# A change to a kernel

A Trainium2 kernel in raw Bass. Each change is traced through the code before it is run; then its result is given, and at the end why.

## The inputs

From the reference program:

~~~python
kernel_name = 'mk_gps_d1_gnn_r8_305a37'
~~~

The reference program's inputs, by name, type and shape:

~~~text
x: float32 [12500, 256]
src: int32 [200000]
dst: int32 [200000]
L0_gnn_weight: float32 [256, 256]
L0_gnn_attn_l: float32 [4, 64]
L0_gnn_attn_r: float32 [4, 64]
L0_mix_Wq: float32 [256, 256]
L0_mix_Wk: float32 [256, 256]
L0_mix_Wv: float32 [256, 256]
L0_mix_Wm: float32 [256, 256]
L0_mix_W1: float32 [512, 512]
L0_mix_W2: float32 [512, 256]
L0_mix_g1: float32 [256]
L0_mix_b1: float32 [256]
L0_mix_g2: float32 [256]
L0_mix_b2: float32 [256]
L0_ffn_sW1: float32 [256, 256]
L0_ffn_sb1: float32 [256]
L0_ffn_sW2: float32 [256, 128]
L0_ffn_sb2: float32 [128]
L0_ffn_sW3: float32 [128, 256]
L0_ffn_sb3: float32 [256]
L0_ffn_eW1: float32 [4, 256, 128]
L0_ffn_eb1: float32 [4, 128]
L0_ffn_eW2: float32 [4, 128, 64]
L0_ffn_eb2: float32 [4, 64]
L0_ffn_eW3: float32 [4, 64, 256]
L0_ffn_eb3: float32 [4, 256]
L0_ffn_gW: float32 [256, 4]
L0_ffn_gb: float32 [4]
~~~

## The kernel

This version passes the check below. Parts that the changes do not touch are left out, as marked.

~~~python
from contextlib import ExitStack
import concourse.bass as bass
from concourse import mybir
F32 = mybir.dt.float32
F32R = mybir.dt.float32r
I32 = mybir.dt.int32
ALU = mybir.AluOpType
ACT = mybir.ActivationFunctionType
AXX = mybir.AxisListType.X
N_NODES = 12500
C = 256
HEADS, HEAD_CH = 4, 64
MIX_HEADS, MIX_CH = 8, 32
EXPERTS, TOPK = 4, 2
LN_EPS, ATT_EPS = 1e-5, 1e-6
P = 128
R = 125
T = 4
GR = R * T
NG = N_NODES // GR
CK = C // P
BANK = 512
XT_W = C + HEADS
XA_W = XT_W + HEADS
KX_W = C + 2
QUAD = 32
SPRAY = 112
PARTS = (0, 8, 16)
LAST_E1, LAST_OUT, END_OUT, S2_BANK = (6, 2, 3, 4), (6, 7, 2, 3), (0, 1, 6, 7), 7
W_AT, W_TOTAL = {}, 0
for _name, _chunks, _cols in (("Wq", 2, 256), ("W1", 4, 512), ("W2", 4, 256), ("sW1", 2, 256), ("sW2", 2, 128),
                              ("sW3", 1, 256), ("eW1", 8, 128), ("eW3", 2, 256)):
    W_AT[_name] = (W_TOTAL, _cols)
    W_TOTAL += _chunks * _cols
SEMAPHORES = (
    "base", "den", "den_rows", "dx", "e1_mm", "e1_relu", "e2_hi", "e2_lo", "e2_mm", "e2_relu", "e2g",
    "g_hi", "g_split", "gate_rows", "gates", "gath0", "gath1", "gb", "gnn", "gw", "h_lo", "h_mm", "h_relu", "hb_mm", "ident", "lg", "lg_mm", "lt_mm",
    "idx0", "idx1", "k_exp", "kden", "k_hi", "k_mm", "k_split", "kf", "kvT", "kv_mm", "kx", "kxT", "kxs", "kxt_mm", "mT",
    "mT_hi", "m_mm", "m_norm", "masks", "mt", "mv_m", "mv_x1", "mv_y", "mv_z", "out", "out_mm", "p1_act",
    "p1_dve", "p1_pe", "p1_pool", "q", "q_den", "q_exp", "q_min", "q_mm", "qz", "qz_hi", "rs_m", "rs_x1", "rs_y",
    "rs_z", "s1_lo", "s1_mm", "s1_relu", "s2_lo", "s2_mm", "s2_relu", "scaleT", "scale_t", "soft_exp", "soft_sub",
    "st0", "st1", "t", "tab0", "tab1", "tables", "top_exp", "w2", "w2_mean", "w_first", "w_hi", "w_later", "w_lo",
    "w_split1", "xT_free", "xl0", "xl1", "xo0", "xo1", "x0", "x1", "x1T", "x1T_hi", "x1t", "x_split", "xmid", "xn1", "xr_hi",
    "xr_ones", "t_out", "t_s1", "t_s2", "xt_mm", "xts", "y", "y0", "y1", "zT", "zf", "z_hi", "z_norm", "zeroed", "zt",
)
FIRST_LOADS, LATER_LOADS = 4, 27
def gps_layer(nc, A):
    ctx = ExitStack()
    with ctx:
        def sb(name, shape, dt=F32, stack=ctx):
            return stack.enter_context(nc.sbuf_tensor(name, shape, dt))
        S = {name: ctx.enter_context(nc.semaphore("s_" + name)) for name in SEMAPHORES}
        def due(count):
            return not isinstance(count, int) or count > 0
# ... lines 55 to 67 left out
        ident = sb("ident", [P, P])
        w_hi = sb("w_hi", [P, W_TOTAL], F32R)
        w_lo = sb("w_lo", [P, W_TOTAL], F32R)
        out_bias = sb("out_bias", [P, C], F32R)
        gate_sel = sb("gate_sel", [P, 2, P], F32R)
        gate_w = sb("gate_w", [P, CK, QUAD])
        second_w = sb("second_w", [P, EXPERTS, HEAD_CH])
# ... lines 75 to 80 left out
        e1_bias = sb("e1_bias", [P, EXPERTS])
        s2_bias = sb("s2_bias", [P, 1])
        e2_bias = sb("e2_bias", [P, 2])
        beats = sb("beats", [R, EXPERTS, 2, EXPERTS])
        neg_half = sb("neg_half", [R, T])
        eps = sb("eps", [R, T])
        scale_rows = sb("scale_rows", [R, T, QUAD])
# ... lines 88 to 110 left out
        low_rows = sb("low_rows", [P, QUAD + 1])
# ... lines 112 to 129 left out
        gw_raw = sb("gw_raw", [P, CK, EXPERTS], stack=ctx1)
# ... lines 131 to 143 left out
        base = sb("base", [R, T, C])
        xmid = [sb(f"xmid{n}", [R, T, C]) for n in range(2)]
        scaleT = sb("scaleT", [P, GR], F32R)
# ... lines 147 to 149 left out
        kden = sb("kden", [P, CK, QUAD])
# ... lines 151 to 156 left out
        h_hi = sb("h_hi", [P, 4, GR], F32R)
        h_lo = sb("h_lo", [P, 4, GR], F32R)
# ... lines 159 to 162 left out
        e1 = sb("e1", [P, EXPERTS, GR])
        s2_hi = sb("s2_hi", [P, GR], F32R)
        s2_lo = sb("s2_lo", [P, GR], F32R)
        relu = [sb(f"relu{n}", [P, 2, GR]) for n in range(3)]
        gb_bc = sb("gb_bc", [R, EXPERTS])
# ... lines 168 to 172 left out
        cmpb = sb("cmpb", [R, T, EXPERTS, 2, EXPERTS])
        rank = sb("rank", [R, T, EXPERTS])
        top_e = sb("top_e", [R, T, EXPERTS])
        top_s = sb("top_s", [R, T])
        top_hi = sb("top_hi", [R, T, EXPERTS], F32R)
        gnn = sb("gnn", [R, T, HEAD_CH])
        psum = ctx.enter_context(nc.psum_tensor("psum", [P, 8, BANK], F32))
        def colT(b, n=None):
            return psum[:, b, 0:GR] if n is None else psum[:, b:b + n, 0:GR]
        def rowt(b, j):
            return psum[0:R, b + j // 2, (j % 2) * C:(j % 2 + 1) * C]
        def rows4(b):
            return psum[0:R, b:b + 2, :].rearrange("p b (j n) -> p (b j) n", j=2)
        def wslice(t, name, chunk, lo=0, n=None):
            at, cols = W_AT[name]
            at += chunk * cols + lo
            return t[:, at:at + (cols if n is None else n)]
        def split_mm(pe, out, w, x, first, last):
            (wh, wl), (xh, xl) = w, x
            pe.matmul(out, wh, xh, start=first, stop=False)
            pe.matmul(out, wh, xl, start=False, stop=False)
            return pe.matmul(out, wl, xh, start=False, stop=last)
        block = ctx.enter_context(nc.Block())
        def steps(eng, step, first, last):
            turns = (last - first) // 2
            with eng.Fori(first, first + 2 * turns, 2) as i:
                step(i, first % 2)
                step(i + 1, (first + 1) % 2)
            for i in range(first + 2 * turns, last):
# ... lines 202 to 225 left out
        def _(sp):
# ... lines 227 to 250 left out
            def load_weights(v):
# ... lines 252 to 262 left out
                elif v == 7:
                    load(wr("sW3", 1), rows_of("L0_ffn_sW3"))
                    load(wr("eW3", 2), A["L0_ffn_eW3"].rearrange("e g n -> (e g) n").rearrange(
# ... lines 266 to 287 left out
                elif v in (15, 16, 17):
                    at = PARTS[v - 15]
                    load(ob_raw[at:at + EXPERTS, :], A["L0_ffn_eb3"])
                    load(ob_raw[at + EXPERTS:at + EXPERTS + 1, :], A["L0_ffn_sb3"].rearrange("(o n) -> o n", o=1))
# ... lines 292 to 352 left out
            for pair in range(2):
                cols = slice(2 * pair * C, 2 * (pair + 1) * C)
# ... lines 355 to 359 left out
        def _(pe):
            def transposes(src, b, done, norm=None, before=0):
                for j in range(T):
                    if norm is not None:
                        pe.wait_ge(S[norm], before + j + 1)
                    for c in range(CK):
                        last = pe.transpose(psum[:, b + c, j * R:(j + 1) * R], src[:, j, c * P:(c + 1) * P],
                                            ident[0:R, 0:R])
                last.then_inc(S[done], 1)
            def tile(t, c, j):
                return t[:, c, j * R:(j + 1) * R]
# ... lines 371 to 374 left out
            def p1_k(v, par):
# ... lines 376 to 378 left out
                for j in range(T):
                    for c in range(CK):
                        last = split_mm(pe, rowt(2, j), (tile(x1T_hi[par], c, j), tile(x1T_lo[par], c, j)),
                                        (wk_hi[:, c, :], wk_lo[:, c, :]), c == 0, c == CK - 1)
                last.then_inc(S["k_mm"], 1)
            def p1_table(v, par, pair):
                if due(2 * v + pair):
                    pe.wait_ge(S["xts"], 2 * v + pair)
                for j in (2 * pair, 2 * pair + 1):
                    for c in range(CK):
                        last = split_mm(pe, psum[0:R, 4 + j % 2, 0:XA_W],
# ... lines 390 to 392 left out
            def p1_kx(v, par, pair, first=False, last=False):
# ... lines 394 to 396 left out
                for j in (2 * pair, 2 * pair + 1):
                    for q in range(CK):
                        end = split_mm(pe, psum[:, 6 + q, 0:KX_W],
                                       (k_hi[par][:, j, q * P:(q + 1) * P], k_lo[par][:, j, q * P:(q + 1) * P]),
                                       (xr_hi[par][:, j, :], xr_lo[par][:, j, :]),
                                       first and j == 0, last and j == T - 1)
                if pair == 1:
                    end.then_inc(S["kx"], 1)
            def phase1(v, par, kx=True, more=True):
# ... lines 406 to 408 left out
                for pair in range(2):
                    p1_table(v, par, pair)
                    if kx:
                        p1_kx(v - 1, 1 - par, pair, first=isinstance(v, int) and v == 1)
            def hidden(name, chunk, o, b, x, n=CK):
                for c in range(n):
                    last = split_mm(pe, colT(b), (wslice(w_hi, name, chunk + c, o * P, P),
                                                  wslice(w_lo, name, chunk + c, o * P, P)),
# ... lines 417 to 423 left out
            def p2_den(i, bank=6):
                pe.wait_ge(S["q"], i + 1)
                for q in range(CK):
                    for j in range(T):
                        last = pe.matmul(psum[j * QUAD:(j + 1) * QUAD, bank, 0:R], kden[:, q, :], tile(qf, q, j),
                                         start=q == 0, stop=q == CK - 1)
                last.then_inc(S["den"], 1)
            def p2_expand(i, bank=6):
                pe.wait_ge(S["den_rows"], i + 1)
                for q in range(CK):
                    pe.matmul(colT(bank + q), den_sel[:, q, :], rdenT[:], start=True, stop=True).then_inc(S["dx"], 1)
            def p2_m(i):
                pe.wait_ge(S["qz"], i + 1)
                for j in range(T):
                    for q in range(CK):
                        last = split_mm(pe, rowt(6, j), (tile(z_hi, q, j), tile(z_lo, q, j)),
# ... lines 440 to 442 left out
            def w1_part(half, o, b, x):
                for c in range(CK):
                    k = 2 * half + c
                    last = split_mm(pe, colT(b), (wslice(w_hi, "W1", k, o * P, P), wslice(w_lo, "W1", k, o * P, P)),
                                    (x[0][:, c, :], x[1][:, c, :]), k == 0, k == 3)
                return last
            pe.wait_ge(S["ident"], 1)
# ... lines 450 to 456 left out
            for o in range(4):
                for c in range(CK):
                    last = pe.matmul(psum[:, 0, o:o + 1], wslice(w_raw, "W1", 2 + c, o * P, P), b1_col[:, c:c + 1],
                                     start=c == 0, stop=c == CK - 1)
            last.then_inc(S["hb_mm"], 1)
            pe.wait_ge(S["w_lo"], 1)
# ... lines 463 to 468 left out
            for c in range(CK):
                for q in range(CK):
                    last = pe.transpose(psum[:, 4 + c, q * P:(q + 1) * P], kx[:, q, c * P:(c + 1) * P], ident[:])
# ... lines 472 to 475 left out
            for q in range(CK):
                for c in range(CK):
                    last = pe.matmul(psum[:, 1, q * P:(q + 1) * P], wv[:, c, q * P:(q + 1) * P],
# ... lines 479 to 483 left out
            for q in range(CK):
                last = pe.matmul(psum[:, 5, q * C:(q + 1) * C], kvT[:, q, :], wm[:, q, :], start=True, stop=True)
            last.then_inc(S["p1_pe"], 1)
            def w2_pair(i, pair, c):
                if pair == 0:
                    if due(2 * i):
                        pe.wait_ge(S["h_lo"], 2 * i)
                if c:
                    if pair == 1:
                        pe.wait_ge(S["e1_relu"], 4 * (i - 2) + 1)
                    elif due(2 * (i - 1)):
                        pe.wait_ge(S["s1_relu"], 2 * (i - 1))
                for j in (2 * pair, 2 * pair + 1):
                    for k in range(4):
# ... lines 498 to 503 stand in the diff
                    e = 2 * q + m
                    last = pe.matmul(psum[m * HEAD_CH:(m + 1) * HEAD_CH, 2 + q, 0:GR], second_w[:, e, :], e1[:, e, :],
                                     start=True, stop=True)
                last.then_inc(S["e2_mm"], 1)
            def phase2(i, par, a=True, b=True, c=True, own_q=True):
                xT, mT, zT = (xT_hi[par], xT_lo[par]), (mT_hi, mT_lo), (z_hi, z_lo)
                xT_old = (xT_hi[1 - par], xT_lo[1 - par])
                def transpose_scales():
                    if due(i - 1):
                        pe.wait_ge(S["gate_rows"], i - 1)
                    pe.transpose(psum[:, 5, 0:R], flat(scale_rows), ident[0:R, 0:R]).then_inc(S["scale_t"], 1)
                def logits_of_z():
                    pe.wait_ge(S["zf"], i - 1)
                    for c in range(CK):
                        for j in range(T):
                            last = pe.matmul(psum[j * QUAD:(j + 1) * QUAD, 1, 0:R], gate_w[:, c, :], tile(zf, c, j),
# ... lines 520 to 542 left out
                if c:
# ... lines 544 to 548 left out
                    else:
                        if due(2 * (i - 2)):
                            pe.wait_ge(S["e2g"], 2 * (i - 2))
# ... lines 552 to 559 left out
                if c:
# ... lines 561 to 565 left out
                    for e in range(EXPERTS):
                        if e == 2:
                            pe.wait_ge(S["s1_relu"], 2 * (i - 2) + 1)
                            pe.transpose(psum[0:R, 5, 0:P], logitsT[:], ident[:]).then_inc(S["lt_mm"], 1)
                        hidden("eW1", 2 * e, 0, 1 + e, zT).then_inc(S["e1_mm"], 1)
# ... lines 571 to 579 left out
                if c:
                    if due(i - 1):
                        pe.wait_ge(S["s1_lo"], i - 1)
                    if due(4 * (i - 1)):
                        pe.wait_ge(S["e1_relu"], 4 * (i - 1))
# ... lines 585 to 587 left out
                    if due(i - 1):
                        pe.wait_ge(S["scaleT"], i - 1)
                    if due(i - 1):
                        pe.wait_ge(S["s2_relu"], i - 1)
                    for q in range(2):
                        last = pe.matmul(colT(4 + q), gate_sel[:, q, :], scaleT[:], start=True, stop=True)
                    last.then_inc(S["gb"], 1)
                if a:
                    p2_m(i)
                    if c:
                        if due(2 * (i - 1)):
                            pe.wait_ge(S["e2g"], 2 * (i - 1))
                        hidden_of_xn()
                if c:
                    if due(i - 1):
# ... lines 603 to 613 stand in the diff
                        for q in range(2):
                            last = split_mm(pe, out, (tile(h_hi, q, j), tile(h_lo, q, j)),
                                            (wslice(w_hi, "eW3", q), wslice(w_lo, "eW3", q)), False, q == 1)
                    last.then_inc(S["out_mm"], 1)
            def expert(e, bank):
                hidden("eW1", 2 * e, 0, bank, (z_hi, z_lo)).then_inc(S["e1_mm"], 1)
            def logits_and_s1(i):
                pe.wait_ge(S["zT"], i - 1)
                hidden("sW1", 0, 0, 5, (z_hi, z_lo)).then_inc(S["s1_mm"], 1)
                pe.wait_ge(S["zf"], i - 1)
                for c in range(CK):
                    for j in range(T):
                        last = pe.matmul(psum[j * QUAD:(j + 1) * QUAD, 1, 0:R], gate_w[:, c, :], tile(zf, c, j),
                                         start=c == 0, stop=c == CK - 1)
                last.then_inc(S["lg_mm"], 1)
                hidden("sW1", 0, 1, 0, (z_hi, z_lo)).then_inc(S["s1_mm"], 1)
            def turn_logits(i):
                pe.wait_ge(S["lg"], i - 1)
                pe.wait_ge(S["s1_relu"], 2 * (i - 2) + 1)
                pe.transpose(psum[0:R, 5, 0:P], logitsT[:], ident[:]).then_inc(S["lt_mm"], 1)
            def turn_gates(i):
                pe.wait_ge(S["gate_rows"], i - 1)
                pe.transpose(psum[:, 5, 0:R], flat(scale_rows), ident[0:R, 0:R]).then_inc(S["scale_t"], 1)
            def second_shared(bank):
                hidden("sW2", 0, 0, bank, (s1_hi, s1_lo)).then_inc(S["s2_mm"], 1)
            def spread_gates(i):
                pe.wait_ge(S["scaleT"], i - 1)
                pe.wait_ge(S["s2_relu"], i - 1)
                for q in range(2):
                    last = pe.matmul(colT(4 + q), gate_sel[:, q, :], scaleT[:], start=True, stop=True)
                last.then_inc(S["gb"], 1)
            def out_shared(i, banks, lows):
# ... lines 646 to 652 stand in the diff
                for q in range(2):
                    last = split_mm(pe, psum[0:R, banks[j], 0:C], (tile(h_hi, q, j), tile(h_lo, q, j)),
                                    (wslice(w_hi, "eW3", q), wslice(w_lo, "eW3", q)), False, q == 1)
                return last
            def last_turn():
                i, xT_old, mT = NG, (xT_hi[1 - NG % 2], xT_lo[1 - NG % 2]), (mT_hi, mT_lo)
                pe.wait_ge(S["y"], i - 1)
                transposes(row_n, 0, "mt", "m_norm", T * (i - 1))
                w1_part(0, 2, 6, xT_old)
                w1_part(0, 3, 7, xT_old)
                pe.wait_ge(S["mT"], i)
                for o in range(2):
                    w1_part(1, o, 4 + o, mT).then_inc(S["h_mm"], 1)
                transposes(row_z, 0, "zt", "z_norm", T * (i - 2))
                for o in range(2, 4):
# ... lines 668 to 675 left out
                pe.wait_ge(S["h_lo"], 2 * i)
                pe.wait_ge(S["s1_relu"], 2 * (i - 1))
                for pair in range(2):
                    for j in (2 * pair, 2 * pair + 1):
                        for k in range(4):
                            last = split_mm(pe, rowt(0, j), (tile(h_hi, k, j), tile(h_lo, k, j)),
                                            (wslice(w_hi, "W2", k), wslice(w_lo, "W2", k)), k == 0, k == 3)
# ... lines 683 to 692 left out
                pe.wait_ge(S["e2_lo"], i - 1)
# ... lines 694 to 699 left out
            def end_turn():
                i = NG + 1
                pe.wait_ge(S["e2g"], 2 * (i - 2))
# ... lines 703 to 705 left out
                for e in range(EXPERTS):
# ... lines 707 to 715 left out
                pe.wait_ge(S["e2_lo"], i - 1)
# ... lines 717 to 725 left out
            def turn1():
# ... lines 727 to 742 left out
                pe.wait_ge(S["h_lo"], 2)
                for pair in range(2):
                    for j in (2 * pair, 2 * pair + 1):
                        for k in range(4):
                            last = split_mm(pe, rowt(0, j), (tile(h_hi, k, j), tile(h_lo, k, j)),
                                            (wslice(w_hi, "W2", k), wslice(w_lo, "W2", k)), k == 0, k == 3)
# ... lines 749 to 758 left out
        def _(act):
# ... lines 760 to 770 left out
            def p1_copyT(v, par):
# ... lines 772 to 776 left out
                act.activation(x1T_hi[par][:], colT(0, 2), ACT.Copy).then_inc(S["x1T_hi"], 1)
            def phase1(v, par, more=2):
# ... lines 779 to 784 left out
                for pair in range(2):
# ... lines 786 to 789 left out
                    act.activation(als[par][:, 2 * pair:2 * pair + 2, :], psum[0:R, 4:6, XT_W:XA_W], ACT.Copy)
                    act.activation(xts[par][:, 2 * pair:2 * pair + 2, :], psum[0:R, 4:6, 0:XT_W],
                                   ACT.Copy).then_inc(S["xts"], 1)
# ... lines 793 to 801 left out
            for v in range(NG - 3, NG):
                phase1(v, v % 2, more=NG - 1 - v)
                if v == NG - 2:
                    act.wait_ge(S["w2_mean"], 1)
                    for k in range(4):
                        act.activation(wslice(w_hi, "W2", k), wslice(w_raw, "W2", k), ACT.Identity,
                                       bias=w2_nmean[:, k:k + 1])
                if v == NG - 1:
                    for c in range(CK):
                        act.activation(wslice(w_hi, "W1", 2 + c), wslice(w_raw, "W1", 2 + c), ACT.Identity,
                                       scale=g1_col[:, c:c + 1])
                lo, hi = plain_parts[v - (NG - 3)]
                act.activation(w_hi[:, lo:hi], w_raw[:, lo:hi], ACT.Copy).then_inc(S["w_hi"], 1)
            def p2_exp(i):
                act.wait_ge(S["q_min"], i + 1)
                act.activation(qf[:], qf[:], ACT.Exp).then_inc(S["q_exp"], 1)
            p2_exp(0)
            act.wait_ge(S["kxt_mm"], 1)
            act.activation(kxT[:], psum[:, 4:6, 0:C], ACT.Copy).then_inc(S["kxT"], 1)
            act.wait_ge(S["p1_pe"], 1)
            act.activation(g_hi[:], psum[:, 5, :].rearrange("p (q n) -> p q n", q=CK),
                           ACT.Copy).then_inc(S["g_hi"], 1)
            act.drain().then_inc(S["p1_act"], 1)
            def relu_split(out, hi, b, bias, count, mm, done):
                if due(count):
                    act.wait_ge(S[mm], count)
                act.activation(out, colT(b), ACT.Relu, bias=bias)
                act.activation(hi, colT(b), ACT.Relu, bias=bias).then_inc(S[done], 1)
            def copy_scales(i):
# ... lines 831 to 838 stand in the diff
                act.activation(e1[:, e, :], colT(bank), ACT.Relu, bias=e1_bias[:, e:e + 1]).then_inc(S["e1_relu"], 1)
            def soft_exp(i, a, c):
                act.wait_ge(S["soft_sub"], i + 1)
                part = slice(0 if c else 1, 2 if a else 1)
                act.activation(soft_e[:, part, :, :], soft[:, part, :, :], ACT.Exp).then_inc(S["soft_exp"], 1)
            def phase2(i, par, a=True, b=True, c=True, own_q=True):
                if b:
                    if due(i):
                        act.wait_ge(S["mt"], i)
                    act.activation(mT_hi[:], colT(0, 2), ACT.Copy).then_inc(S["mT_hi"], 1)
                if c:
                    if due(i - 1):
                        act.wait_ge(S["rs_z"], i - 1)
                    if due(i - 2):
                        act.wait_ge(S["zt"], i - 2)
                    normalize(row_z, lambda j: xmid[par][:, j, :], LZ, "z_norm")
                if b:
                    if due(i - 2):
                        act.wait_ge(S["e2_lo"], i - 2)
                for o in range(2):
                    if b:
                        relu_split(relu[0][:, o, :], h_hi[:, o, :], 4 + o, h_bias[:, o:o + 1],
                                   4 * (i - 1) + o + 1, "h_mm", "h_relu")
                    if c and o == 0:
                        if due(i - 1):
                            act.wait_ge(S["zt"], i - 1)
                        act.activation(z_hi[:], colT(0, 2), ACT.Copy).then_inc(S["z_hi"], 1)
                if c:
                    act.wait_ge(S["zT"], i - 1)
                    act.activation(zf[:], colT(0, 2), ACT.Copy).then_inc(S["zf"], 1)
                if b:
                    act.wait_ge(S["h_lo"], 2 * (i - 1))
                    for o in range(2, 4):
                        relu_split(relu[1][:, o - 2, :], h_hi[:, o, :], 4 + o, h_bias[:, o:o + 1],
                                   4 * (i - 1) + o + 1, "h_mm", "h_relu")
                if c:
                    if due(i - 2):
                        act.wait_ge(S["s2_lo"], i - 2)
                    for o in range(2):
                        relu_split(relu[2][:, o, :], s1_hi[:, o, :], 5 if o == 0 else 0, s1_bias[:, o:o + 1],
                                   2 * (i - 2) + o + 1, "s1_mm", "s1_relu")
                        if o == 0:
                            act.wait_ge(S["lg_mm"], i - 1)
                            act.activation(logitsT[:], psum[:, 1, 0:R], ACT.Copy).then_inc(S["lg"], 1)
                if a and own_q:
                    p2_exp(i)
                if c:
                    for e in range(EXPERTS):
# ... lines 887 to 894 left out
                if a:
                    for q in range(CK):
                        act.wait_ge(S["q_den"], 2 * i + q + 1)
                        act.activation(z_hi[:, q, :], qf[:, q, :], ACT.Copy).then_inc(S["qz_hi"], 1)
                if c:
                    if due(i - 1):
                        act.wait_ge(S["s1_lo"], i - 1)
                    relu_split(relu[2][:, 0, :], s2_hi[:], 4, s2_bias[:, 0:1], i - 1, "s2_mm", "s2_relu")
                    act.wait_ge(S["h_lo"], 2 * (i - 1) + 1)
                    for q in range(2):
                        if due(2 * (i - 2) + q + 1):
                            act.wait_ge(S["e2_mm"], 2 * (i - 2) + q + 1)
                        act.activation(relu[0][:, q, :], colT(2 + q), ACT.Relu,
                                       bias=e2_bias[:, q:q + 1]).then_inc(S["e2_relu"], 1)
                    for q in range(2):
                        if due(2 * (i - 2) + q + 1):
                            act.wait_ge(S["e2g"], 2 * (i - 2) + q + 1)
                        act.activation(h_hi[:, q, :], relu[0][:, q, :], ACT.Copy).then_inc(S["e2_hi"], 1)
                if a:
                    act.wait_ge(S["rs_m"], i + 1)
                    normalize(row_n, lambda j: rowt(6, j), LM, "m_norm")
                if a and not c:
                    soft_exp(i, a, c)
            def s1_and_logits(i):
                act.wait_ge(S["s2_lo"], NG - 2)
                if i > NG:
                    act.wait_ge(S["t_s2"], 1)
                for o in range(2):
                    relu_split(relu[2][:, o, :], s1_hi[:, o, :], 5 if o == 0 else 0, s1_bias[:, o:o + 1],
                               2 * (i - 2) + o + 1, "s1_mm", "s1_relu")
                    if o == 0:
                        act.wait_ge(S["lg_mm"], i - 1)
                        act.activation(logitsT[:], psum[:, 1, 0:R], ACT.Copy).then_inc(S["lg"], 1)
# ... lines 928 to 930 left out
            def second_shared(i):
                relu_split(relu[2][:, 0, :], s2_hi[:], S2_BANK, s2_bias[:, 0:1], i - 1, "s2_mm", "s2_relu")
            def second_experts(i):
                for q in range(2):
                    act.wait_ge(S["e2_mm"], 2 * (i - 2) + q + 1)
                    act.activation(relu[0][:, q, :], colT(2 + q), ACT.Relu,
                                   bias=e2_bias[:, q:q + 1]).then_inc(S["e2_relu"], 1)
                for q in range(2):
                    act.wait_ge(S["e2g"], 2 * (i - 2) + q + 1)
                    act.activation(h_hi[:, q, :], relu[0][:, q, :], ACT.Copy).then_inc(S["e2_hi"], 1)
            def last_turn():
                i, par = NG, NG % 2
                act.wait_ge(S["mt"], i)
                act.activation(mT_hi[:], colT(0, 2), ACT.Copy).then_inc(S["mT_hi"], 1)
# ... lines 945 to 947 left out
                act.wait_ge(S["e2_lo"], i - 2)
                for o in range(2):
                    relu_split(relu[0][:, o, :], h_hi[:, o, :], 4 + o, h_bias[:, o:o + 1],
                               4 * (i - 1) + o + 1, "h_mm", "h_relu")
                    if o == 0:
                        act.wait_ge(S["zt"], i - 1)
                        act.activation(z_hi[:], colT(0, 2), ACT.Copy).then_inc(S["z_hi"], 1)
                act.wait_ge(S["zT"], i - 1)
                act.activation(zf[:], colT(0, 2), ACT.Copy).then_inc(S["zf"], 1)
                act.wait_ge(S["h_lo"], 2 * (i - 1))
                for o in range(2, 4):
                    relu_split(relu[1][:, o - 2, :], h_hi[:, o, :], 4 + o, h_bias[:, o:o + 1],
# ... lines 960 to 970 left out
                act.wait_ge(S["h_lo"], 2 * i - 1)
                second_experts(i)
            def end_turn():
# ... lines 974 to 977 left out
                act.activation(z_hi[:], colT(0, 2), ACT.Copy).then_inc(S["z_hi"], 1)
                act.wait_ge(S["zT"], i - 1)
                act.activation(zf[:], colT(0, 2), ACT.Copy).then_inc(S["zf"], 1)
# ... lines 981 to 990 left out
                act.wait_ge(S["e2_lo"], i - 2)
                second_experts(i)
            def query_high(i):
                for q in range(CK):
                    act.wait_ge(S["q_den"], 2 * i + q + 1)
                    act.activation(z_hi[:, q, :], qf[:, q, :], ACT.Copy).then_inc(S["qz_hi"], 1)
            def message_rows(i):
                act.wait_ge(S["rs_m"], i + 1)
                normalize(row_n, lambda j: rowt(6, j), LM, "m_norm")
# ... lines 1000 to 1004 left out
            def turn1():
                act.wait_ge(S["mt"], 1)
                leave_phase1(act)
                act.activation(mT_hi[:], colT(0, 2), ACT.Copy).then_inc(S["mT_hi"], 1)
                for o in range(4):
                    relu_split(relu[o // 2][:, o % 2, :], h_hi[:, o, :], 4 + o, h_bias[:, o:o + 1], o + 1,
# ... lines 1011 to 1023 left out
        def _(dve):
# ... lines 1025 to 1044 left out
            for s in range(2):
                tt(attn_prod[:, s, :, :], wx_raw[:, :, 0:C],
                   attn_bc[:, s, :].unsqueeze(1).broadcast_to([P, CK, C]), ALU.mult)
# ... lines 1048 to 1059 left out
            def phase1(v, par, more=2):
# ... lines 1061 to 1071 left out
                stt(kf[par][:], rows4(2), 1.0, kf[par][:], ALU.add, ALU.max).then_inc(S["kf"], 1)
                if more >= 1:
                    p1_lowT(v + 1, 1 - par)
                dve.drain()
                dve.tensor_copy(k_hi[par][:], kf[par][:]).then_inc(S["k_hi"], 1)
            p1_stats(1, 1)
            p1_lowT(0, 0)
            phase1(0, 0)
            phase1(1, 1)
            steps(dve, phase1, 2, NG - 3)
            w2 = w_raw[:, W_AT["W2"][0]:W_AT["W2"][0] + 4 * C].rearrange("p (k n) -> p k n", k=4)
            per = MIX_HEADS // CK
            def small_constants():
                dve.memset(head_mask[:], 0.0)
                dve.drain()
# ... lines 1087 to 1097 stand in the diff
                dve.wait_ge(S["zeroed"], 1)
                dve.tensor_copy(gate_w[:, :, 0:EXPERTS], gw_raw[:])
# ... lines 1100 to 1105 stand in the diff
                       low_rows[:, at[0]:at[0] + per].unsqueeze(2).broadcast_to([P, per, MIX_CH]),
                       low_rows[:, at[1]:at[1] + per].unsqueeze(2).broadcast_to([P, per, MIX_CH]), ALU.add)
                dve.reduce_sum(low_rows[:, QUAD:QUAD + 1], low_rows[:, MIX_HEADS:2 * MIX_HEADS], AXX)
                dve.drain()
# ... lines 1110 to 1115 stand in the diff
                tt(w_lo[:, lo:hi], w_raw[:, lo:hi], w_hi[:, lo:hi], ALU.subtract).then_inc(S["w_lo"], 1)
                if n == 1:
                    for k in range(4):
                        stt(wslice(w_lo, "W2", k), wslice(w_raw, "W2", k), w2_nmean[:, k:k + 1],
                            wslice(w_hi, "W2", k), ALU.add, ALU.subtract)
            def feature_low(i, bank=6):
                dve.wait_ge(S["q_mm"], i + 1)
                if due(2 * i):
                    dve.wait_ge(S["qz_hi"], 2 * i)
                ts(qf[:], colT(bank, 2), 0.0, None, ALU.min).then_inc(S["q_min"], 1)
            def feature_high(i, bank=6):
                dve.wait_ge(S["q_exp"], i + 1)
                stt(qf[:], colT(bank, 2), 0.0, qf[:], ALU.max, ALU.add).then_inc(S["q"], 1)
            for v in range(NG - 3, NG):
                phase1(v, v % 2, more=NG - 1 - v)
# ... lines 1131 to 1135 left out
            dve.wait_ge(S["w_hi"], 3)
            for c in range(CK):
                stt(wslice(w_lo, "W1", 2 + c), wslice(w_raw, "W1", 2 + c), g1_col[:, c:c + 1],
                    wslice(w_hi, "W1", 2 + c), ALU.mult, ALU.subtract)
# ... lines 1140 to 1143 left out
            dve.tensor_copy(kx[:], psum[:, 6:8, 0:KX_W]).then_inc(S["kxs"], 1)
            dve.drain()
            for q in range(CK):
                at = kden[:, q, :].rearrange("p (d n) -> p d n", n=MIX_HEADS)[:, :, q * per:(q + 1) * per]
                last = ts(at, head_mask[:, 0:P:MIX_CH].unsqueeze(1).broadcast_to([P, QUAD // MIX_HEADS, per]),
# ... lines 1149 to 1151 left out
            dve.tensor_copy(h_bias[:], psum[:, 0, 0:4])
            def soft_chain_in(i, par, a, c):
                if a:
                    dve.wait_ge(S[f"gath{par}"], 8 * dma16(i, par))
                    tt(soft[:, 1, :, :], ag[par][:], xg[par][:, :, C:C + HEADS], ALU.add)
                    dve.drain()
                if c:
                    dve.wait_ge(S["lt_mm"], i - 1)
                    rows = psum[0:R, 5, 0:P].rearrange("p (j n) -> p j n", j=T)
                    tt(soft[:, 0, :, :], rows[:, :, 0:EXPERTS],
                       gb_bc[:].unsqueeze(1).broadcast_to([R, T, EXPERTS]), ALU.add)
# ... lines 1163 to 1168 left out
                tt(s, s, m.unsqueeze(3).broadcast_to(s.shape), ALU.subtract).then_inc(S["soft_sub"], 1)
            def soft_views(t, a, c):
                lo, hi = (0 if c else 1), (2 if a else 1)
                return t[:, lo:hi, :, :], soft_s[:, lo:hi, :]
            def soft_chain_out(i, a, c):
# ... lines 1174 to 1179 left out
                last = tt(s, s, m.unsqueeze(3).broadcast_to(s.shape), ALU.mult)
# ... lines 1181 to 1183 left out
            def compare(i):
                g = soft[:, 0, :, :]
                for n, op in enumerate((ALU.is_ge, ALU.is_gt)):
                    tt(cmpb[:, :, :, n, :], g.unsqueeze(2).broadcast_to([R, T, EXPERTS, EXPERTS]),
                       g.unsqueeze(3).broadcast_to([R, T, EXPERTS, EXPERTS]), op)
                dve.drain()
                cm = cmpb[:].rearrange("p t e n j -> p t (e n j)")
                tt(cm, cm, beats[:].rearrange("p e n j -> p (e n j)").unsqueeze(1).broadcast_to(
                    [R, T, 2 * EXPERTS * EXPERTS]), ALU.mult)
                dve.drain()
                dve.reduce_sum(rank[:], cmpb[:].rearrange("p t e n j -> p t e (n j)"), AXX)
            def top_weights(i):
# ... lines 1196 to 1206 left out
                tt(top_e[:], top_e[:], top_s[:].unsqueeze(2).broadcast_to([R, T, EXPERTS]), ALU.mult)
# ... lines 1208 to 1210 left out
                for at in (PARTS[0], PARTS[2]):
                    dve.tensor_copy(scale_rows[:, :, at:at + EXPERTS], top_hi[:])
                at = PARTS[1]
                tt(scale_rows[:, :, at:at + EXPERTS], top_e[:], top_hi[:], ALU.subtract).then_inc(S["gate_rows"], 1)
            def one_over_den(i, bank=6):
                dve.wait_ge(S["den"], i + 1)
                rden = psum[:, bank, P:P + R]
                ts(rden, psum[:, bank, 0:R], ATT_EPS, None, ALU.add)
# ... lines 1219 to 1223 left out
                for j in range(T):
                    part = slice(j * QUAD, (j + 1) * QUAD)
                    last = stt(rdenT[part, j * R:(j + 1) * R], rden_hi[part, 0:R], low_rows[part, QUAD:QUAD + 1],
                               rden[part, :], ALU.mult, ALU.add)
                last.then_inc(S["den_rows"], 1)
            def y_stats_end(i):
                if due(2 * i):
                    dve.wait_ge(S["w2"], 2 * i)
                stats(LY, (2, 3), lambda j: rowt(0, j))
                aggregate(LY, "mv_y")
            def residual(v, par, tiles):
# ... lines 1235 to 1237 left out
                for j in tiles:
                    last = stt(base[:, j, :], xb[par][:, j, :], rn2[par][:, 0, j:j + 1], b2_bc[:], ALU.mult, ALU.add)
                if T - 1 in tiles:
                    last.then_inc(S["t"], 1)
            def graph_layer(v, par):
                dve.drain()
                if due(v):
                    dve.wait_ge(S["base"], v)
                for h in range(HEADS):
                    for j in range(T):
                        part = xg[par][:, j, h * HEAD_CH:(h + 1) * HEAD_CH]
                        al = soft_e[:, 1, j, h:h + 1]
                        if h == 0:
                            last = ts(gnn[:, j, :], part, al, rn2[par][:, 1, j:j + 1], ALU.mult, ALU.add)
                        else:
                            last = stt(gnn[:, j, :], part, al, gnn[:, j, :], ALU.mult, ALU.add)
# ... lines 1254 to 1256 left out
            def phase2(i, par, a=True, b=True, c=True, more=True, q_at=None):
# ... lines 1258 to 1282 left out
                if b:
# ... lines 1284 to 1287 left out
                    stats(LY, (0, 1), lambda j: rowt(0, j))
                if b and not c:
                    y_stats_end(i)
                if a:
                    for q in range(CK):
                        dve.wait_ge(S["dx"], 2 * i + q + 1)
# ... lines 1294 to 1300 left out
                if c:
                    if due(2 * (i - 1)):
                        dve.wait_ge(S["e2_relu"], 2 * (i - 1))
                    if due(i - 1):
                        dve.wait_ge(S["gb"], i - 1)
                    for q in range(2):
                        tt(relu[0][:, q, :], relu[0][:, q, :], colT(4 + q), ALU.mult).then_inc(S["e2g"], 1)
                if a:
                    if due(i):
                        dve.wait_ge(S["rs_m"], i)
                    for pair in range(2):
                        dve.wait_ge(S["m_mm"], 2 * i + pair + 1)
                        stats(LM, (2 * pair, 2 * pair + 1), lambda j: rowt(6, j))
                    aggregate(LM, "mv_m")
                if c:
                    for q in range(2):
                        if due(2 * (i - 2) + q + 1):
                            dve.wait_ge(S["e2_hi"], 2 * (i - 2) + q + 1)
                        last = tt(h_lo[:, q, :], relu[0][:, q, :], h_hi[:, q, :], ALU.subtract)
                    last.then_inc(S["e2_lo"], 1)
                if b:
# ... lines 1322 to 1325 left out
                    for j in range(T):
                        last = stt(xmid[1 - par][:, j, :], rowt(0, j), rs[LY][:, j:j + 1], g2_bc[:],
# ... lines 1328 to 1330 left out
                    if due(i):
                        dve.wait_ge(S["base"], i)
                    tt(xmid[1 - par][:], xmid[1 - par][:], base[:], ALU.add).then_inc(S["xmid"], 1)
# ... lines 1334 to 1342 left out
                if c:
                    if due(i - 1):
                        dve.wait_ge(S["out_mm"], i - 1)
                    tt(xmid[par][:], xmid[par][:], rows4(2), ALU.add).then_inc(S["out"], 1)
            def gated(i):
                dve.wait_ge(S["gb"], i - 1)
                for q in range(2):
                    dve.wait_ge(S["e2_relu"], 2 * (i - 2) + q + 1)
                    tt(relu[0][:, q, :], relu[0][:, q, :], colT(4 + q), ALU.mult).then_inc(S["e2g"], 1)
                for q in range(2):
                    dve.wait_ge(S["e2_hi"], 2 * (i - 2) + q + 1)
                    last = tt(h_lo[:, q, :], relu[0][:, q, :], h_hi[:, q, :], ALU.subtract)
                last.then_inc(S["e2_lo"], 1)
            def s2_low(i):
                dve.wait_ge(S["s2_relu"], i - 1)
                tt(s2_lo[:], relu[2][:, 0, :], s2_hi[:], ALU.subtract).then_inc(S["t_s2"], 1)
# ... lines 1359 to 1361 left out
            def last_turn():
# ... lines 1363 to 1371 left out
                bv = base[:].rearrange("p j (h d) -> p j h d", h=HEADS)
                tt(bv, bv, gnn[:].unsqueeze(2).broadcast_to([R, T, HEADS, HEAD_CH]), ALU.add)
# ... lines 1374 to 1380 left out
                stats(LY, (0, 1), lambda j: rowt(0, j))
# ... lines 1382 to 1384 left out
                for j in range(T):
                    last = stt(to[:, j, :], rowt(0, j), rs[LY][:, j:j + 1], g2_bc[:], ALU.mult, ALU.mult)
                last.then_inc(S["y"], 1)
                dve.drain()
                tt(to[:], to[:], base[:], ALU.add)
# ... lines 1390 to 1395 left out
            def end_turn():
# ... lines 1397 to 1399 left out
                for pair in range(2):
                    at, b = xmid[1 - par][:, 2 * pair:2 * pair + 2, :], LAST_OUT[2 * pair]
                    last = tt(at, at, psum[0:R, b:b + 2, 0:C], ALU.add)
# ... lines 1403 to 1412 left out
                for pair in range(2):
                    at, b = xmid[par][:, 2 * pair:2 * pair + 2, :], END_OUT[2 * pair]
                    dve.wait_ge(S["out_mm"], i - 2 + pair + 1)
                    tt(at, at, psum[0:R, b:b + 2, 0:C], ALU.add).then_inc(S["t_out"], 1)
            def over_den(i, bank):
                for q in range(CK):
                    dve.wait_ge(S["dx"], 2 * i + q + 1)
# ... lines 1420 to 1425 left out
            def message_stats(i):
                if due(i):
                    dve.wait_ge(S["rs_m"], i)
                for pair in range(2):
                    dve.wait_ge(S["m_mm"], 2 * i + pair + 1)
                    stats(LM, (2 * pair, 2 * pair + 1), lambda j: rowt(6, j))
                aggregate(LM, "mv_m")
            def turn0():
                dve.wait_ge(S["kv_mm"], 1)
                for q in range(CK):
                    last = tt(kvT[:, q, :], psum[:, 1, q * P:(q + 1) * P], head_mask[:], ALU.mult)
# ... lines 1437 to 1439 left out
                tt(g_lo[:], psum[:, 5, :].rearrange("p (q n) -> p q n", q=CK), g_hi[:],
# ... lines 1441 to 1449 left out
            def turn1():
# ... lines 1451 to 1461 left out
                stats(LY, (0, 1), lambda j: rowt(0, j))
                soft_chain_in(1, 1, True, False)
                y_stats_end(1)
                bv = base[:].rearrange("p j (h d) -> p j h d", h=HEADS)
                tt(bv, bv, gnn[:].unsqueeze(2).broadcast_to([R, T, HEADS, HEAD_CH]), ALU.add).then_inc(S["base"], 1)
                soft_chain_out(1, True, False)
                feature_low(2, 2)
                dve.memset(scaleT[:].bitcast(F32), 0.0)
                dve.wait_ge(S["rs_y"], 1)
                for j in range(T):
                    last = stt(xmid[0][:, j, :], rowt(0, j), rs[LY][:, j:j + 1], g2_bc[:], ALU.mult, ALU.mult)
                last.then_inc(S["y"], 1)
                dve.drain()
                tt(xmid[0][:], xmid[0][:], base[:], ALU.add).then_inc(S["xmid"], 1)
# ... lines 1476 to 1489 left out
        def _(pool):
            ptt, pts = pool.tensor_tensor, pool.tensor_scalar
            def rstd(which, mvs, count, done, plus_one=None):
                if due(count):
                    pool.wait_ge(S[mvs], count)
                ptt(veps[which][:], mv[which][:, :, 1], eps[:], ALU.add)
# ... lines 1496 to 1499 left out
                if plus_one is not None:
                    pts(plus_one, rs[which][:], 1.0, None, ALU.add)
                ptt(nm[which][:], nmean[which][:], rs[which][:], ALU.mult).then_inc(S[done], 1)
            pool.memset(ident[:], 0.0)
# ... lines 1504 to 1506 left out
            pool.affine_select(out=ident[:], in_=ident[:], compare_op=ALU.not_equal, fill=1.0, base=0,
                               pattern=[[-1, P]], channel_multiplier=1).then_inc(S["ident"], 1)
            rstd(LX[0], "mv_x1", 1, "rs_x1", plus_one=rn1[0][:, 0, :])
            pool.memset(gate_w[:], 0.0)
            pool.memset(ob_raw[0:QUAD, :], 0.0)
            pool.memset(out_bias[:].bitcast(F32), 0.0).then_inc(S["zeroed"], 1)
# ... lines 1513 to 1537 left out
            for at in (PARTS[0], PARTS[2]):
                pool.memset(scale_rows[:, :, at + EXPERTS:at + EXPERTS + 1], 1.0)
            for n, sign in ((0, 1), (1, -1)):
                last = pool.affine_select(out=beats[:, :, n, :], in_=beats[:, :, n, :], compare_op=ALU.is_gt, fill=0.0,
                                          base=0, pattern=[[sign, EXPERTS], [-sign, EXPERTS]], channel_multiplier=0)
# ... lines 1543 to 1554 left out
            def low(out, src, hi, done):
                ptt(out, src, hi, ALU.subtract).then_inc(S[done], 1)
            def phase2(i, par, a=True, b=True, c=True, more=True):
# ... lines 1558 to 1560 left out
                if b:
                    for n in range(2):
                        if due(4 * (i - 1) + 2 * n + 2):
                            pool.wait_ge(S["h_relu"], 4 * (i - 1) + 2 * n + 2)
                        low(h_lo[:, 2 * n:2 * n + 2, :], relu[n][:], h_hi[:, 2 * n:2 * n + 2, :], "h_lo")
# ... lines 1566 to 1569 left out
                if b:
# ... lines 1571 to 1576 left out
                    bv = base[:].rearrange("p j (h d) -> p j h d", h=HEADS)
                    ptt(bv, bv, gnn[:].unsqueeze(2).broadcast_to([R, T, HEADS, HEAD_CH]),
                        ALU.add).then_inc(S["base"], 1)
                    if ahead:
                        gathers(1 - par, (0, 1))
                if c:
                    if due(i - 1):
                        pool.wait_ge(S["s2_relu"], i - 1)
                    low(s2_lo[:], relu[2][:, 0, :], s2_hi[:], "s2_lo")
# ... lines 1586 to 1597 left out
            def last_turn():
                i = NG
                for n in range(2):
                    pool.wait_ge(S["h_relu"], 4 * (i - 1) + 2 * n + 2)
                    low(h_lo[:, 2 * n:2 * n + 2, :], relu[n][:], h_hi[:, 2 * n:2 * n + 2, :], "h_lo")
# ... lines 1603 to 1616 left out
            def turn1():
                for n in range(2):
                    pool.wait_ge(S["h_relu"], 2 * n + 2)
                    low(h_lo[:, 2 * n:2 * n + 2, :], relu[n][:], h_hi[:, 2 * n:2 * n + 2, :], "h_lo")
# ... lines 1621 to 1652 left out
~~~

## The check

Each version is built for the chip and then run in the instruction-level simulator with its race detector on. The run must end, and the outputs must be finite and agree with the reference within bounds. A version can fail by a data race, a semaphore race, a deadlock, NaN or inf, wrong values, a read of memory that it has not written, or a refusal by the build. The simulator fills memory that was never written with NaN and refuses most reads of bytes that still belong to an earlier tile.

## Change 1, to the kernel above

~~~diff
--- before.py
+++ after.py
@@ -498,6 +498,9 @@
                         last = split_mm(pe, rowt(0, j), (tile(h_hi, k, j), tile(h_lo, k, j)),
                                         (wslice(w_hi, "W2", k), wslice(w_lo, "W2", k)), k == 0, k == 3)
                 last.then_inc(S["w2"], 1)
+            def bias_of_gates(out, j, first):
+                part = slice(j * QUAD, (j + 1) * QUAD)
+                pe.matmul(out, scaleT[part, j * R:(j + 1) * R], out_bias[part, :], start=first, stop=False)
             def second_experts(i, q):
                 pe.wait_ge(S["e1_relu"], 4 * (i - 2) + 2 * q + 2)
                 for m in range(2):
@@ -603,11 +606,14 @@
                         pe.wait_ge(S["s2_lo"], i - 1)
                     if due(2 * (i - 1)):
                         pe.wait_ge(S["e2_relu"], 2 * (i - 1))
+                    for first in range(2):
+                        for j in (first, first + 2):
+                            bias_of_gates(rowt(2, j), j, first == 0)
+                        for j in (first, first + 2):
+                            split_mm(pe, rowt(2, j), (s2_hi[:, j * R:(j + 1) * R], s2_lo[:, j * R:(j + 1) * R]),
+                                     (wslice(w_hi, "sW3", 0), wslice(w_lo, "sW3", 0)), False, False)
                     for j in range(T):
                         out = rowt(2, j)
-                        pe.matmul(out, scaleT[:, j * R:(j + 1) * R], out_bias[:], start=True, stop=False)
-                        split_mm(pe, out, (s2_hi[:, j * R:(j + 1) * R], s2_lo[:, j * R:(j + 1) * R]),
-                                 (wslice(w_hi, "sW3", 0), wslice(w_lo, "sW3", 0)), False, False)
                         if j == 0:
                             if due(i - 1):
                                 pe.wait_ge(S["e2_lo"], i - 1)
@@ -646,7 +652,8 @@
                 pe.wait_ge(S["t_s2"], lows)
                 pe.wait_ge(S["e2_relu"], 2 * (i - 1))
                 for j in range(T):
-                    pe.matmul(psum[0:R, banks[j], 0:C], scaleT[:, j * R:(j + 1) * R], out_bias[:], start=True, stop=False)
+                    bias_of_gates(psum[0:R, banks[j], 0:C], j, True)
+                for j in range(T):
                     split_mm(pe, psum[0:R, banks[j], 0:C], (s2_hi[:, j * R:(j + 1) * R], s2_lo[:, j * R:(j + 1) * R]),
                              (wslice(w_hi, "sW3", 0), wslice(w_lo, "sW3", 0)), False, False)
             def out_experts(banks, j):
@@ -831,8 +838,8 @@
                 if due(i - 1):
                     act.wait_ge(S["scale_t"], i - 1)
                 for j in range(T):
-                    last = act.activation(scaleT[0:QUAD, j * R:(j + 1) * R], psum[j * QUAD:(j + 1) * QUAD, 5, 0:R],
-                                          ACT.Copy)
+                    part = slice(j * QUAD, (j + 1) * QUAD)
+                    last = act.activation(scaleT[part, j * R:(j + 1) * R], psum[part, 5, 0:R], ACT.Copy)
                 last.then_inc(S["scaleT"], 1)
             def expert(i, e, bank):
                 act.wait_ge(S["e1_mm"], 4 * (i - 2) + e + 1)
@@ -1087,11 +1094,6 @@
                 for h in range(P // MIX_CH):
                     dve.memset(head_mask[h * MIX_CH:(h + 1) * MIX_CH, h * MIX_CH:(h + 1) * MIX_CH], 1.0)
                 dve.wait_ge(S["w_later"], 16 * LATER_LOADS)
-                for e in range(EXPERTS):
-                    hi, lo = PARTS[0] + e, PARTS[1] + e
-                    tt(gate_sel[:, e // 2, e % 2 * HEAD_CH:(e % 2 + 1) * HEAD_CH],
-                       ident[:, hi:hi + 1].broadcast_to([P, HEAD_CH]),
-                       ident[:, lo:lo + 1].broadcast_to([P, HEAD_CH]), ALU.add)
                 dve.reduce_sum(low_rows[:, 0:QUAD], ident[:].rearrange("p (j r) -> p r j", r=QUAD), AXX)
                 dve.reduce_sum(third[:], ident[:, PARTS[2]:PARTS[2] + 8], AXX)
                 dve.tensor_copy(ob_hi[0:QUAD, :], ob_raw[0:QUAD, :])
@@ -1100,6 +1102,11 @@
                 dve.drain()
                 ts(third[:], third[:], -1.0, None, ALU.mult)
                 dve.reduce_sum(w2_nmean[:], w2, AXX)
+                for e in range(EXPERTS):
+                    hi, lo = PARTS[0] + e, PARTS[1] + e
+                    tt(gate_sel[:, e // 2, e % 2 * HEAD_CH:(e % 2 + 1) * HEAD_CH],
+                       low_rows[:, hi:hi + 1].broadcast_to([P, HEAD_CH]),
+                       low_rows[:, lo:lo + 1].broadcast_to([P, HEAD_CH]), ALU.add)
                 for q in range(CK):
                     at = [d + q * per for d in (0, MIX_HEADS)]
                     tt(den_sel[:, q, :].rearrange("p (h n) -> p h n", h=per),
@@ -1110,6 +1117,9 @@
                 ts(low_rows[:, QUAD:QUAD + 1], low_rows[:, QUAD:QUAD + 1], -1.0, None, ALU.mult)
                 ts(w2_nmean[:], w2_nmean[:], -1.0 / C, None, ALU.mult).then_inc(S["w2_mean"], 1)
                 stt(out_bias[0:QUAD, :], ob_hi[0:QUAD, :], third[0:QUAD, :], ob_raw[0:QUAD, :], ALU.mult, ALU.add)
+                dve.drain()
+                for j in range(1, T):
+                    dve.tensor_copy(out_bias[j * QUAD:(j + 1) * QUAD, :], out_bias[0:QUAD, :])
             def second_parts(n):
                 dve.wait_ge(S["w_hi"], n + 1)
                 lo, hi = plain_parts[n]
~~~

### Trace

1. The diff, in order.
   - PE gains `bias_of_gates`: a K=32 matmul from `scaleT[part, ...]` and `out_bias[part, :]`, with `part` = 0:32, 32:64, 64:96, 96:128.
   - `phase2` on PE: bias and sW3 matmuls move ahead of the j loop, in order (0,2), (1,3), with start true only in the first pass. Banks 2 and 3.
   - `out_shared`: four biases first, then four sW3 splits, on `banks[j]`.
   - `copy_scales` on ACT: writes quadrant j of `scaleT` instead of quadrant 0.
   - `small_constants`: `gate_sel` is built from `low_rows` after the drain instead of from `ident` before it.
   - `out_bias` rows 0:32 are copied to the three other quadrants after a new drain.

2. Does each bias still compute the same sum? The transposed scales have row 32j+r for tile j. ACT copies `psum[part, 5, 0:R]` to `scaleT[part, j*R:(j+1)*R]`, so input and output start on one quadrant. For j=3 that is partitions 96..127, columns 375..499. The bias reads exactly that block against `out_bias[96:128]`, a copy of rows 0:32. The former version used rows 0:32 and zeros below them, so the product is the same.

3. `spread_gates` and its `phase2` counterpart still contract all 128 partitions: `pe.matmul(colT(4 + q), gate_sel[:, q, :], scaleT[:], ...)`. Are the off-diagonal blocks finite and zero? `dve.memset(scaleT[:].bitcast(F32), 0.0)` in `turn1` covers every partition and column, and ACT writes only diagonal blocks afterwards. For column 130 (j=1), only partitions 32..63 are nonzero.

4. `gate_sel` must then select rows by p mod 32. `reduce_sum(low_rows[:, 0:QUAD], ident...rearrange("p (j r) -> p r j"))` gives 1 where p%32 == r. For e=3: hi=3, lo=11, so partitions 3, 11, 35, 43, 67, 75, 99, 107 hold 1. With column 130, only 35 and 43 meet nonzero data: high plus low part of gate 3. With the old 3 and 11 alone the value would be lost, so the hunks agree.

5. Is `low_rows` complete when `gate_sel` reads it? Its reduce precedes `dve.drain()`, and the moved block follows that drain. The later reduce and scale write only column 32 (`QUAD:QUAD+1`), while `gate_sel` uses columns 0..3 and 8..11. No overlap.

6. `out_bias`: Pool zeroes it and increments `zeroed`; DVE has `dve.wait_ge(S["zeroed"], 1)` before. The `stt` fills rows 0:32, the new drain follows, then copies for j=1,2,3 read rows 0:32 and write 32:64, 64:96, 96:128. Each copy has one SBUF tensor input and follows the new drain, so the two-input quadrant hang of the Trainium skill's VectorE page cannot arise. F32R to F32R leaves the already rounded values.

7. Does PE see these writes? The copies sit after the `w2_mean` increment, as the `stt` did. They and `gate_sel` precede, in the strict-FIFO DVE queue, the `w_lo` increments of `second_parts` and the later DVE events (`kxs`, `den_rows`, `y`) that PE's phase-2 work depends on. PE waits on `w_lo` before any of its phase-2 matmuls, and first uses `out_bias` in a turn with c, i=2. The order is carried by increments that follow the writes.

8. PSUM bits in `phase2`. `rowt(2, j)`: j=0 is bank 2 columns 0..255, j=1 bank 2 columns 256..511, j=2 and j=3 likewise in bank 3. Pass first=0: bias 0 starts and clears bank 2 in all four quadrants (125 output partitions), bias 2 does the same in bank 3; the sW3 splits for 0 and 2 add. Pass first=1: bias 1 has start false, its columns' bits are clear, so it overwrites. Would a second start have destroyed group 0? It would, since group 0 awaits eW3, but `first == 0` is false here. Bias 3 is the same in bank 3. The eW3 splits then add to all four regions. This is the disjoint-column idiom of the Trainium skill's PSUM page.

9. Row tiles. That page says different row tiles must not write one bank at once. Bias 0 (rows 0) goes to bank 2, bias 2 (rows 64) to bank 3; then full-height sW3 matmuls, which occupy every row group, stand before bias 1 (rows 32, bank 2) and bias 3 (rows 96, bank 3). No two neighbouring K=32 matmuls share a bank. In `out_shared` the banks are 6,7,2,3 and 0,1,6,7: four distinct banks in each call, so four starts also clear nothing of one another.

10. Early writes: tiles 1 to 3 now land before the `e2_lo` wait. Could bank 3 still be read? The last previous users are the second-expert outputs, read by ACT from `colT(2 + q)`. At i=2 the wait is `e2_relu` ≥ 2, both q=0 and q=1; at i=10 it is 18, and ACT's increments through that turn total 2*(10-1)=18. DVE's product reads banks 4 and 5, not 2 and 3. The `s2_lo` wait also stands above the new loop. In `out_shared` no wait lay between tiles, so moving the biases loses none.

11. Overwriting `scaleT` in the next turn: the last PE readers are the biases, now earlier than before and still ahead of `out_mm`. Reads before writes are no weaker. ACT's first write follows `scale_t`, and the memset is one instruction over all quadrants, so its ordering against quadrant 0 is that of the others.

12. Legality: both operands of each bias start on the same partition, 0/32/64/96, allowed row tile positions; both are F32R; M=125, N=256 fp32 fits half a bank. ACT writes 32 partitions from a quadrant start. No buffer is added, so space is unchanged.

13. Forecast: no fault appears. The riskiest new access is bias 1 writing into bank 2 while group 0 is open; `first == 0` keeps its start flag off, and the full-height sW3 matmuls stand between the row tiles. The remaining doubt is in how the simulator orders K=32 row tiles against full matmuls.

Verdict before the run: it passes the check (chance of passing: 88 in 100).

### Result

The version failed with a data race.

~~~text
PsumBankConflict: PSUM bank conflict (core 0): PE WRITE(psum) and the earlier PE WRITE(psum) both use PSUM bank 2, partitions 0-31, and nothing orders them: the earlier instruction is PE instruction #2443 and engine PE is only synchronized with PE instructions through #2406. PSUM collision: two Tensor Engine matmuls from different row tiles (stationary operands at SBUF partitions 0 and 32, tiling mode 32x128) write the same PSUM bank quadrant (partitions 0-124 and 0-124) without ordering. The PE array runs different row tiles of one tiling mode concurrently; on trn2 this is NRT error 1004 (PSUM_COLLISION) at 4 or more fp32 columns per matmul and silently wrong sums at 1-2 columns.
Prior Instruction I-1599 :  PE Matmult wait:S[s_e2_relu]>=2 out=[dt.float32@psum_set+1024:[[4096, 125], [1, 256]]] in=[dt.float32r@out_bias_set:[[256, 32], [1, 256]], dt.float32r@scaleT_set:[[500, 32], [1, 125]]] start_tensor_calc=True stop_tensor_calc=False tile_size=(32, 128) tile_position=(0, 0) 
Current Instruction I-1607 :  PE Matmult out=[dt.float32@psum_set+1280:[[4096, 125], [1, 256]]] in=[dt.float32r@out_bias_set+8192:[[256, 32], [1, 256]], dt.float32r@scaleT_set+16125:[[500, 32], [1, 125]]] start_tensor_calc=False stop_tensor_calc=False tile_size=(32, 128) tile_position=(32, 0) 
~~~

## Trying a fix

The message sets I-1599, bias 0 (row tile 0, psum+1024), against I-1607, bias 1 (row tile 32, psum+1280). These element offsets are columns 0 and 256 of bank 2; `out_bias`+8192 is 32*256 and `scaleT`+16125 is 32*500+125. In `phase2`, `bias_of_gates(rowt(2, j), j, first == 0)` gives each bank two row tiles: 0 and 32 in bank 2, 64 and 96 in bank 3. Step 9 takes the full-height sW3 matmuls as a fence, but PE is synchronized only through #2406, before #2443. A repair can supply a completion wait between the two passes. These four row tiles cannot share two banks without such a wait or an explicit drain. `out_shared` gives each tile its own bank, so it needs none inside a call.

~~~diff
--- before.py
+++ after.py
@@ -34,5 +34,5 @@
     W_TOTAL += _chunks * _cols
 SEMAPHORES = (
-    "base", "den", "den_rows", "dx", "e1_mm", "e1_relu", "e2_hi", "e2_lo", "e2_mm", "e2_relu", "e2g",
+    "base", "bias_mm", "den", "den_rows", "dx", "e1_mm", "e1_relu", "e2_hi", "e2_lo", "e2_mm", "e2_relu", "e2g",
     "g_hi", "g_split", "gate_rows", "gates", "gath0", "gath1", "gb", "gnn", "gw", "h_lo", "h_mm", "h_relu", "hb_mm", "ident", "lg", "lg_mm", "lt_mm",
     "idx0", "idx1", "k_exp", "kden", "k_hi", "k_mm", "k_split", "kf", "kvT", "kv_mm", "kx", "kxT", "kxs", "kxt_mm", "mT",
@@ -501,5 +501,5 @@
             def bias_of_gates(out, j, first):
                 part = slice(j * QUAD, (j + 1) * QUAD)
-                pe.matmul(out, scaleT[part, j * R:(j + 1) * R], out_bias[part, :], start=first, stop=False)
+                return pe.matmul(out, scaleT[part, j * R:(j + 1) * R], out_bias[part, :], start=first, stop=False)
             def second_experts(i, q):
                 pe.wait_ge(S["e1_relu"], 4 * (i - 2) + 2 * q + 2)
@@ -608,6 +608,10 @@
                         pe.wait_ge(S["e2_relu"], 2 * (i - 1))
                     for first in range(2):
+                        if first == 1:
+                            pe.wait_ge(S["bias_mm"], 2 * (i - 1))
                         for j in (first, first + 2):
-                            bias_of_gates(rowt(2, j), j, first == 0)
+                            bias = bias_of_gates(rowt(2, j), j, first == 0)
+                            if first == 0:
+                                bias.then_inc(S["bias_mm"], 1)
                         for j in (first, first + 2):
                             split_mm(pe, rowt(2, j), (s2_hi[:, j * R:(j + 1) * R], s2_lo[:, j * R:(j + 1) * R]),
~~~

Biases 0 and 2 each raise `bias_mm` on completion, and PE waits for 2*(i-1) before biases 1 and 3: 2 at i=2, two more each turn. The next turn's increments follow the wait in PE's order, so none can race. The increments precede the wait, so it cannot deadlock. One semaphore is added. The remaining risk is a conflict between turns, though the `e2_relu` waits should cover it, or a hidden complaint about the open groups. Chance of passing: 86 in 100.

The patched version stopped with an error in the simulator.

~~~text
RuntimeError: I-1623: start=False matmul into psum outside an open accumulation group in that PSUM bank (none started, already stopped, or the data belongs to another group): missing start=True?
~~~

### A second try, on top of the first

The bank conflict is gone; the first patch cured it, and a second fault that it hid now shows. The message names only I-1623, so its place is counted, likely with one number per wait. From bias 0 at I-1599: bias 2, six sW3 matmuls, the new wait, biases 1 and 3, six sW3 matmuls and the `e2_lo` wait reach I-1616. The six eW3 matmuls of tile 0 are I-1617 to I-1622, and I-1623 is tile 1's first. Tile 0's last one passes `q == 1` as stop and closes the group of bank 2, which tile 1 shares since change 1 took its own start away. A repair can stop once per bank, at its odd tile. `out_shared` starts, and `out_experts` stops, each tile in its own bank.

~~~diff
--- before.py
+++ after.py
@@ -624,5 +624,6 @@
                         for q in range(2):
                             last = split_mm(pe, out, (tile(h_hi, q, j), tile(h_lo, q, j)),
-                                            (wslice(w_hi, "eW3", q), wslice(w_lo, "eW3", q)), False, q == 1)
+                                            (wslice(w_hi, "eW3", q), wslice(w_lo, "eW3", q)), False,
+                                            q == 1 and j % 2 == 1)
                     last.then_inc(S["out_mm"], 1)
             def expert(e, bank):
~~~

Bias 0 and bias 2 open banks 2 and 3, and only the last eW3 matmul of tiles 1 and 3 now closes them, so every matmul without start falls inside an open group. The stop flag changes no value, and DVE reads both banks only after `out_mm`, when both are closed. The count of `bias_mm` is unchanged. What remains is a complaint on reading tile 0's columns, if stop were tracked by column, or a fault in a later turn. Chance of passing: 87 in 100.

The patched version passed the check.

The run confirms that the completion wait orders the two row tiles of each bank, and that one stop per bank satisfies the simulator's group check; the patched version was not run on a chip. It cures the race. The stop hunk changes no product: it only closes each group later, and so only quiets the simulator's group check. The I-numbers were counted, not shown; the pass agrees with that count. The calls of `phase2` on PE are among the lines left out, so the `bias_mm` counts rest on i=2 being the first turn with c; the wait `e2_relu` >= 2 in the first message agrees with that.

## Why change 1 failed

The deciding rule stands in the message and on the Trainium skill's PSUM page: different row tiles of one tiling mode must not write one bank × quadrant at the same time, and software must order them. Matmuls issued in between do not count as ordering for the checker. Before the change every bias was a full-height matmul, so no two row tiles met.

The second fault has its own rule. For the simulator's group check, two tiles that share one start therefore share one stop, at the end of the last of them. The `has_written` bits do not follow this: the same page measures no effect of `last_mm`, so on trn2 the early stop would have left the sums alone.

That page measures error 1004 for overlapping row tiles. Whether the full-height splits between them keep these two apart on a chip was not run.

The trace in hindsight. Step 9 went wrong: "full-height sW3 matmuls, which occupy every row group, stand before bias 1", and it closed on "No two neighbouring K=32 matmuls share a bank". It took interposed matmuls as synchronisation, where a wait on a completed matmul was needed. Step 13 named this very access and the remaining doubt, yet forecast a pass.

Step 8's bit arithmetic holds for the failing version and for the patched version. It followed the start flags and left out the stops: tile 0's eW3 part still ended with stop true, while tile 1 in the same bank had no start of its own.

Steps 2 and 4, on the sums and the gate rows, hold, and so does step 9's count of four distinct banks in `out_shared`.

To carry over. When full-height matmuls are cut into row tiles, list every pair of different row tiles that write one PSUM bank and quadrant. Where the two are of one tiling mode, give them different banks, or order them by a semaphore wait that passes only after the earlier one has completed or by an explicit drain; matmuls issued in between do not count for the checker. When tiles in one bank come to share a start, follow the stop flags too: once a stop has closed the group in that bank, the simulator's group check refuses a further matmul without start there.
